# A change to a kernel

A Trainium2 kernel in Tile for eight cores. Each change is traced through the code before it is run; then its result is given, and at the end why.

## The inputs

From the reference program:

~~~python
kernel_name = 'mk_adaln_d1_jaxref_r4_8ba7d6'
~~~

The reference program's inputs, by name, type and shape, before any split over the cores:

~~~text
L0_attn_x: bfloat16 [1, 4096, 256]
L0_attn_Wq: bfloat16 [256, 256]
L0_attn_Wk: bfloat16 [256, 256]
L0_attn_Wv: bfloat16 [256, 256]
L0_attn_Wo: bfloat16 [256, 256]
L0_ffn_ln_scale: bfloat16 [256]
L0_ffn_ln_bias: bfloat16 [256]
L0_ffn_attn_w: bfloat16 [256, 256]
L0_ffn_attn_b: bfloat16 [256]
L0_ffn_gate_w: bfloat16 [8, 256]
L0_ffn_w1: bfloat16 [8, 256, 1024]
L0_ffn_b1: bfloat16 [8, 1024]
L0_ffn_w2: bfloat16 [8, 1024, 256]
L0_ffn_b2: bfloat16 [8, 256]
L0_ffn_next_w: bfloat16 [256, 256]
L0_ffn_next_b: bfloat16 [256]
L0_c: bfloat16 [1, 256]
L0_wmod: bfloat16 [256, 1536]
~~~

## The kernel

This version passes the check below.

~~~python
import numpy as np
import ml_dtypes
import concourse.bass as bass
from concourse import mybir
FP32 = mybir.dt.float32
BF16 = mybir.dt.bfloat16
ALU = mybir.AluOpType
ACT = mybir.ActivationFunctionType
ENG = mybir.EngineType
AX = mybir.AxisListType
SHIFT = 48.0
DEN_MAX, DEN_MIN = 1e35, 1e-31
SCALE = 0.25
S, D, H, HD = 4096, 256, 16, 16
def input_shard_spec():
    return {}
def _consts():
    bf = ml_dtypes.bfloat16
    inv = 1.0 / 10000.0 ** (np.arange(0, HD, 2, dtype=np.float64) / HD)
    ang = np.arange(S, dtype=np.float64)[:, None] * inv[None, :]
    cos = np.repeat(np.cos(ang), 2, axis=1).T
    sin = np.repeat(np.sin(ang), 2, axis=1).T
    ktab = np.tile(np.concatenate([cos, sin], 0), (4, 1)).astype(np.float32)
    qtab = np.zeros((8, 128, 2, 512), np.float32)
    for i in range(8):
        qtab[i, :, 0] = np.tile(cos[:, i::8], (8, 1))
        qtab[i, :, 1] = np.tile(sin[:, i::8], (8, 1))
    ident = np.eye(128, dtype=np.float32)
    pk = np.zeros((128, 256), np.float32)
    qa = np.zeros((128, 256), np.float32)
    qb = np.zeros((128, 256), np.float32)
    for g2 in range(2):
        for g in range(4):
            base = g2 * 64 + g * 16
            col = g2 * 128 + g * 32
            for d in range(16):
                pk[base + d, col + d] = 1
                pk[base + d, col + 16 + d] = 1
                qa[base + d, col + d] = 1
                qb[base + d, col + 16 + d] = 1
                if d % 2 == 0:
                    qb[base + d + 1, col + d] = -1
                    qa[base + d + 1, col + 16 + d] = 1
                else:
                    qb[base + d - 1, col + d] = 1
                    qa[base + d - 1, col + 16 + d] = -1
    perm = np.concatenate([pk, qa, qb, ident], 1).astype(bf)
    mA = np.zeros((8, 128, 128), np.float32)
    mI = np.zeros((128, 18), np.float32)
    p = np.arange(128)
    for h in range(2):
        mI[64 * h : 64 * h + 16, 0:16] = np.eye(16)
        mI[64 * h : 64 * h + 32, 16] = 1
        mI[64 * h + 32 : 64 * h + 64, 17] = 1
        for i in range(8):
            for jj in range(16):
                mA[i, 64 * h + jj] = np.where(p > 8 * jj + i, -1e30, 0.0)
    mB = np.zeros((8, 128, 1024), np.float32)
    for i in range(8):
        mB[i] = np.where(np.arange(1024)[None, :] > 8 * p[:, None] + i, -1e30, 0.0)
    ei = np.zeros((128, 2, 128), np.float32)
    for t2 in range(2):
        for e4 in range(4):
            ei[t2 * 4 + e4, t2, e4 * 32 : e4 * 32 + 32] = 1
    return ktab, qtab, perm, mA.astype(bf), mI.astype(bf), mB.astype(bf), ei.astype(bf), ident
def _pack(segs):
    units, cur, room = [], [], 512
    for kt, lo, hi in segs:
        while lo < hi:
            n = min(room, hi - lo)
            cur.append((kt, lo, lo + n))
            lo += n
            room -= n
            if room == 0:
                units.append(cur)
                cur, room = [], 512
    if cur:
        units.append(cur)
    return units
def _cols(kts, lo, hi):
    return [(kt, max(lo, 16 * kt), hi) for kt in kts]
def _last(units):
    last = {}
    for i, unit in enumerate(units):
        for _, lo, hi in unit:
            for t in range(lo // 128, (hi + 127) // 128):
                last[t] = i
    return [[t for t in range(4) if last[t] == i] for i in range(len(units))]
UNITS_A = _pack(_cols(range(32), 0, 512))
UNITS_B = _pack(
    _cols(range(16), 0, 256)
    + _cols(range(24), 256, 384)
    + _cols(
        [28, 0, 1, 2, 3, 4, 25, 31, 5, 6, 7, 26, 30, 8, 9, 10, 27, 29, 11, 12, 13, 24]
        + [14, 15, 16, 17, 18, 19, 20, 21, 22, 23],
        384, 512,
    )
)
def kernel(tc, ins, outs):
    nc = tc.nc
    out = outs[0]
    x = ins["L0_attn_x"][0]
    ktab, qtab, perm, mA, mI, mB, ei, identf = _consts()
    ktab_d = nc.inline_tensor(ktab, name="ktab_c")
    qtab_d = nc.inline_tensor(qtab, name="qtab_c")
    perm_d = nc.inline_tensor(perm, name="perm_c")
    mA_d = nc.inline_tensor(mA, name="mask_a_c")
    mI_d = nc.inline_tensor(mI, name="mask_i_c")
    mB_d = nc.inline_tensor(mB, name="mask_b_c")
    ei_d = nc.inline_tensor(ei, name="ei_c")
    idf_d = nc.inline_tensor(identf, name="identf_c")
    with (
        tc.sbuf_pool(name="const", bufs=1) as cp,
        tc.sbuf_pool(name="work", bufs=2) as wp,
        tc.sbuf_pool(name="pbuf", bufs=8) as pp,
        tc.psum_pool(name="ps_s", bufs=2) as ps_s,
        tc.psum_pool(name="ps_o", bufs=1) as ps_o,
        tc.psum_pool(name="ps_m", bufs=2) as ps_m,
        tc.manual_schedule(engines={ENG.PE, ENG.Activation, ENG.DVE}),
    ):
        early_cm = tc.sbuf_pool(name="early", bufs=1)
        ep = early_cm.__enter__()
        def psm(dt=FP32):
            return ps_m.tile([128, 512 if dt == FP32 else 1024], dt, name="m", tag="m")
        perm_t = cp.tile([128, 896], BF16, name="perm_t")
        nc.sync.dma_start(out=perm_t[:], in_=perm_d[:, :])
        pid = nc.sync.partition_id()
        ident = perm_t[:, 768:896]
        cT = cp.tile([128, 2], BF16, name="cT")
        wk_n = ep.tile([128, 2, 256], BF16, name="wk_n", tag="wkn")
        wq_n = ep.tile([128, 2, 256], BF16, name="wq_n", tag="wqn")
        wv_n = ep.tile([128, 2, 256], BF16, name="wv_n", tag="wvn")
        wmod = ep.tile([128, 2, 1536], BF16, name="wmod")
        x_own = cp.tile([128, 4, 256], BF16, name="x_own")
        qt_t = ep.tile([128, 2, 512], FP32, name="qt_t")
        mA_t = cp.tile([128, 128], BF16, name="mA_t")
        mI_t = cp.tile([128, 18], BF16, name="mI_t")
        ei_t = cp.tile([128, 2, 128], BF16, name="ei_t")
        idf = cp.tile([128, 128], FP32, name="idf")
        w1 = cp.tile([128, 8, 2, 1024], BF16, name="w1")
        b1p = cp.tile([128, 1024], BF16, name="b1p")
        b2p = cp.tile([128, 256], BF16, name="b2p")
        nbp = cp.tile([128, 256], BF16, name="nbp")
        one0 = cp.tile([128, 128], BF16, name="one0")
        lnsc = cp.tile([128, 2], BF16, name="lnsc")
        lnbi = cp.tile([128, 2], BF16, name="lnbi")
        attb = cp.tile([128, 2], BF16, name="attb")
        def ldw(t, name, eng):
            eng.dma_start(out=t[:], in_=ins[name].rearrange("(k p) d -> p k d", p=128))
        xk = ep.tile([128, 4, 256], BF16, name="xk")
        ctk = ep.tile([128, 512], FP32, name="ctk")
        wm = ins["L0_wmod"].rearrange("(k p) d -> p k d", p=128)
        nc.sync.dma_start(
            out=xk[:],
            in_=x.rearrange("(c t p) d -> c p t d", c=8, p=128)[bass.ds(pid, 1)].rearrange("c p t d -> p (c t) d"),
        )
        warm = ep.tile([128, 512], BF16, name="warm")
        nc.vector.memset(warm[:], 0.0)
        wexp = ep.tile([128, 1], FP32, name="wexp")
        nc.scalar.activation(out=wexp[:], in_=warm[:, 0:1], func=ACT.Exp)
        ldw(wk_n, "L0_attn_Wk", nc.scalar)
        nc.scalar.dma_start(out=cT[:], in_=ins["L0_c"][0, :].rearrange("(k p) -> p k", p=128))
        nc.sync.dma_start(out=wmod[:, :, 0:512], in_=wm[:, :, 0:512])
        nc.sync.dma_start(
            out=x_own[:],
            in_=x.rearrange("(t p i) d -> i p t d", i=8, p=128)[bass.ds(pid, 1)].rearrange("i p t d -> p (i t) d"),
        )
        ldw(wq_n, "L0_attn_Wq", nc.sync)
        nc.sync.dma_start(out=ctk[:], in_=ktab_d[:, bass.ds(pid * 512, 512)])
        ldw(wv_n, "L0_attn_Wv", nc.sync)
        nc.sync.dma_start(out=qt_t[:], in_=qtab_d[bass.ds(pid, 1)].rearrange("i p a n -> p (i a) n"))
        nc.sync.dma_start(out=mI_t[:], in_=mI_d[:, :])
        nc.sync.dma_start(out=mA_t[:], in_=mA_d[bass.ds(pid, 1)].rearrange("i p n -> p (i n)"))
        def late_loads():
            nc.sync.dma_start(out=wmod[:, :, 512:1536], in_=wm[:, :, 512:1536])
            nc.sync.dma_start(out=idf[:], in_=idf_d[:, :])
            nc.sync.dma_start(out=ei_t[:], in_=ei_d[:, :, :])
            nc.sync.dma_start(out=b1p[0:8, :], in_=ins["L0_ffn_b1"][:, :])
            nc.sync.dma_start(out=b2p[0:8, :], in_=ins["L0_ffn_b2"][:, :])
            nc.sync.dma_start(out=nbp[0:1, :], in_=ins["L0_ffn_next_b"].rearrange("(o d) -> o d", o=1))
            for t, n in ((lnsc, "L0_ffn_ln_scale"), (lnbi, "L0_ffn_ln_bias"), (attb, "L0_ffn_attn_b")):
                nc.sync.dma_start(out=t[:], in_=ins[n].rearrange("(k p) -> p k", p=128))
        def load_w1():
            for e in range(8):
                nc.vector.memset(w1[:, e, 0, 0:1], 0.0)
                nc.sync.dma_start(out=w1[:, e], in_=ins["L0_ffn_w1"][e].rearrange("(k p) h -> p k h", p=128))
        nhalf = cp.tile([128, 8], FP32, name="nhalf")
        nc.gpsimd.memset(nhalf[:], -0.5)
        onec = cp.tile([128, 1], BF16, name="onec")
        nc.gpsimd.memset(onec[:], 1.0)
        zer = cp.tile([128, 128], BF16, name="zer")
        nc.gpsimd.memset(zer[:], 0.0)
        ex = cp.tile([128, 2], FP32, name="ex")
        sc = cp.tile([128, 2], BF16, name="sc")
        par = cp.tile([128, 2], FP32, name="par")
        modc = cp.tile([128, 4], FP32, name="modc")
        def silu():
            nc.scalar.activation(out=ex[:], in_=cT[:], func=ACT.Exp, scale=-1.0)
            nc.vector.tensor_scalar(out=ex[:], in0=ex[:], scalar1=1.0, scalar2=None, op0=ALU.add)
            nc.vector.reciprocal(out=ex[:], in_=ex[:])
            nc.vector.tensor_mul(sc[:], cT[:], ex[:])
        def mod_cols():
            mps = ps_o.tile([128, 512], FP32, name="mps", tag="ot0")
            for m in range(4):
                for k in range(2):
                    nc.tensor.matmul(
                        mps[:, m : m + 1], lhsT=wmod[:, k, 128 * m : 128 * m + 128], rhs=sc[:, k : k + 1],
                        start=(k == 0), stop=(k == 1),
                    )
            nc.scalar.copy(out=modc[:, 0:2], in_=mps[:, 0:2])
            nc.scalar.activation(out=modc[:, 2:4], in_=mps[:, 2:4], func=ACT.Identity, bias=1.0)
        WK = ep.tile([128, 2, 512], BF16, name="WK")
        WQA = ep.tile([128, 2, 512], BF16, name="WQA")
        WQB = ep.tile([128, 2, 512], BF16, name="WQB")
        WV = ep.tile([128, 2, 256], BF16, name="WV")
        def wprep(dst, src, po, n, banks):
            for dk in range(2):
                for hf in range(2):
                    nc.tensor.matmul(
                        banks[dk][:, hf * n : hf * n + n], lhsT=src[:, hf, 128 * dk : 128 * dk + 128],
                        rhs=perm_t[:, po : po + n], start=True, stop=True,
                    )
            for dk in range(2):
                nc.scalar.copy(out=dst[:, dk, :], in_=banks[dk][:, 0 : 2 * n])
        def sbanks():
            sp = ps_s.tile([128, 2, 512], FP32, name="sp", tag="sp")
            return [sp[:, 0, :], sp[:, 1, :]]
        def rstd(mv, nt, name, pool):
            ve = pool.tile([128, nt], FP32, name="ve_" + name, tag=f"ve{nt}")
            rs = pool.tile([128, nt], FP32, name="rs_" + name, tag=f"rs{nt}")
            nc.vector.tensor_scalar(out=ve[:], in0=mv[:, :, 1], scalar1=1e-5, scalar2=None, op0=ALU.add)
            nc.gpsimd.tensor_tensor(out=rs[:], in0=ve[:], in1=nhalf[:, 0:nt], op=ALU.pow)
            return rs
        Z = {}
        def normed(src, name, key):
            st = wp.tile([128, 4, 6], FP32, name="st_" + name, tag="st4")
            mv = wp.tile([128, 4, 2], FP32, name="mv_" + name, tag="mv4")
            for t in range(2):
                nc.vector.bn_stats(out=st[:, t, :], in_=src[:, t, :])
            yield
            for t in range(2, 4):
                nc.vector.bn_stats(out=st[:, t, :], in_=src[:, t, :])
            for t in range(4):
                nc.vector.bn_aggr(out=mv[:, t, :], in_=st[:, t, :])
            rs = rstd(mv, 4, name, wp)
            yield
            z = ep.tile([128, 4, 256], BF16, name="z_" + name, tag="z4", bufs=3)
            Z[key] = z
            for t in range(4):
                nc.vector.tensor_scalar(
                    out=z[:, t, :], in0=src[:, t, :], scalar1=mv[:, t, 0:1], scalar2=rs[:, t : t + 1],
                    op0=ALU.subtract, op1=ALU.mult,
                )
                if t % 2:
                    yield
        def step(g):
            if g is not None:
                next(g, None)
        hTk = [ep.tile([128, 512], BF16, name=f"hTk{k}") for k in range(2)]
        hTo = [ep.tile([128, 512], BF16, name=f"hTo{k}") for k in range(2)]
        def transp(z, acc=False):
            if acc:
                ps = [ps_o.tile([128, 1024], BF16, name=f"zt{k}", tag=f"ot{k}") for k in range(2)]
            else:
                ps = [psm(BF16) for _ in range(2)]
            for t in range(4):
                for dk in range(2):
                    nc.tensor.transpose(
                        ps[dk][:, t * 128 : t * 128 + 128], z[:, t, 128 * dk : 128 * dk + 128], ident
                    )
            return ps
        def modulate(ps, dst):
            nc.scalar.activation(
                out=dst[0][:], in_=ps[0][:, 0:512], func=ACT.Identity, scale=modc[:, 2:3], bias=modc[:, 0:1]
            )
            nc.vector.tensor_scalar(
                out=dst[1][:], in0=ps[1][:, 0:512], scalar1=modc[:, 3:4], scalar2=modc[:, 1:2], op0=ALU.mult, op1=ALU.add
            )
        KG = [cp.tile([128, 8, 512], BF16, name=f"KG{G}") for G in range(4)]
        VG = [cp.tile([128, 8, 4, 8, 17], BF16, name=f"VG{h}") for h in range(2)]
        KS = [ep.tile([128, 512], BF16, name=f"KS{G}") for G in range(4)]
        VS = [ep.tile([128, 4, 8, 17], BF16, name=f"VS{h}") for h in range(2)]
        QT = [cp.tile([128, 2, 512], BF16, name=f"QT{G}", tag=f"QT{G}") for G in range(4)]
        def kproj(G):
            ps = psm()
            for dk in range(2):
                nc.tensor.matmul(
                    ps[:], lhsT=WK[:, dk, 128 * G : 128 * G + 128], rhs=hTk[dk][:], start=(dk == 0), stop=(dk == 1)
                )
            nc.vector.tensor_tensor(out=KS[G][:], in0=ps[:], in1=ctk[:], op=ALU.mult)
        def vproj(h, act=False):
            ps = psm()
            for t in range(4):
                for dk in range(2):
                    nc.tensor.matmul(
                        ps[:, t * 128 : t * 128 + 128], lhsT=hTk[dk][:, 128 * t : 128 * t + 128],
                        rhs=WV[:, dk, 128 * h : 128 * h + 128], start=(dk == 0), stop=(dk == 1),
                    )
            copy = nc.scalar.copy if act else nc.vector.tensor_copy
            copy(out=VS[h][:, :, :, 0:16], in_=ps[:].rearrange("p (t h d) -> p t h d", t=4, h=8))
        def share(g):
            moves = [(KG[G][:], KS[G][:]) for G in (2 * g, 2 * g + 1)]
            moves.append(
                (VG[g][:].rearrange("p c t h d -> p c (t h d)"), VS[g][:].rearrange("p t h d -> p (t h d)"))
            )
            with tc.collective(
                replica_groups=[list(range(8))], shared_outs=[m[0] for m in moves], sems=len(moves)
            ) as cc:
                incs = [
                    cc.remote_dma_broadcast_einops(dst, src, remote_sem=sem, repeat="R p f -> S p R f")
                    for sem, (dst, src) in zip(cc.sems, moves)
                ]
                for sem, inc, (dst, _) in zip(cc.sems, incs, moves):
                    cc.wait_inc(sem, inc, acquire=[dst])
        def qproj(G):
            ts = []
            for k, w in enumerate((WQA, WQB)):
                ps = psm()
                for dk in range(2):
                    nc.tensor.matmul(
                        ps[:], lhsT=w[:, dk, 128 * G : 128 * G + 128], rhs=hTo[dk][:], start=(dk == 0), stop=(dk == 1)
                    )
                tt = ep.tile([128, 512], FP32, name="tq", tag=f"tq{k}")
                nc.vector.tensor_tensor(out=tt[:], in0=ps[:], in1=qt_t[:, k, :], op=ALU.mult)
                ts.append(tt)
                yield
            tq = ep.tile([128, 512], BF16, name="tqs", tag="tqs")
            nc.vector.tensor_tensor(out=tq[:], in0=ts[0][:], in1=ts[1][:], op=ALU.add)
            for k in range(2):
                nc.vector.tensor_scalar(
                    out=QT[G][:, k, :], in0=tq[:], scalar1=par[:, k : k + 1], scalar2=None, op0=ALU.mult
                )
            yield
        for h in range(2):
            nc.gpsimd.memset(VS[h][:, :, :, 16:17], 1.0)
        nk, no = normed(xk, "xk", "k"), normed(x_own, "own", "own")
        def warm_up(n):
            ps = ps_s.tile([128, 2, 512], FP32, name="sp", tag="sp")
            for _ in range(n):
                nc.tensor.matmul(ps[:, 0, :], lhsT=warm[:, 0:128], rhs=warm[:], start=True, stop=True)
        warm_up(6)
        wprep(WK, wk_n, 0, 256, sbanks())
        warm_up(4)
        step(nk)
        step(nk)
        silu()
        step(nk)
        step(nk)
        mod_cols()
        wprep(WQA, wq_n, 256, 256, sbanks())
        warm_up(3)
        zk = transp(Z["k"])
        step(no)
        modulate(zk, hTk)
        step(no)
        wprep(WQB, wq_n, 512, 256, sbanks())
        kproj(0)
        step(no)
        step(no)
        kproj(1)
        warm_up(3)
        modulate(transp(Z["own"], acc=True), hTo)
        nc.vector.tensor_copy(out=par[:], in_=mI_t[:, 16:18])
        for _ in qproj(0):
            pass
        wprep(WV, wv_n, 768, 128, sbanks())
        vproj(0, act=True)
        q1 = qproj(1)
        next(q1)
        share(0)
        for t in (b1p, b2p, nbp, one0):
            nc.gpsimd.memset(t[:], 0.0)
        nc.gpsimd.memset(one0[0:1, :], 1.0)
        late_loads()
        GA = cp.tile([128, 256], FP32, name="GA")
        SB = cp.tile([128, 256], FP32, name="SB")
        CB1 = cp.tile([128, 256], FP32, name="CB1")
        GB = cp.tile([128, 256], FP32, name="GB")
        WOP = cp.tile([128, 2, 256], BF16, name="WOP")
        WA = cp.tile([128, 2, 256], BF16, name="WA")
        WN = cp.tile([128, 2, 256], BF16, name="WN")
        def bg_mod():
            scb = ep.tile([128, 2, 128], BF16, name="scb")
            nc.vector.tensor_copy(out=scb[:], in_=sc[:].unsqueeze(2).to_broadcast([128, 2, 128]))
            tmp = ep.tile([128, 2, 256], FP32, name="gtmp", tag="tq1")
            for i, (d0, d1) in enumerate(((GA, SB), (CB1, GB))):
                ps = psm()
                for k in range(2):
                    nc.tensor.matmul(
                        ps[:], lhsT=scb[:, k, :], rhs=wmod[:, k, 512 + 512 * i : 1024 + 512 * i],
                        start=(k == 0), stop=(k == 1),
                    )
                for j, d in enumerate((d0, d1)):
                    src = ps[:, 256 * j : 256 * j + 256]
                    if d is SB:
                        nc.vector.tensor_copy(out=d[:], in_=src)
                    elif d is CB1:
                        nc.vector.tensor_scalar(out=d[:], in0=src, scalar1=1.0, scalar2=None, op0=ALU.add)
                    else:
                        nc.vector.tensor_scalar(
                            out=tmp[:, 0, :], in0=src, scalar1=0.0, scalar2=2.0, op0=ALU.is_ge, op1=ALU.mult
                        )
                        nc.vector.tensor_scalar(
                            out=tmp[:, 1, :], in0=src, scalar1=-1.0, scalar2=None, op0=ALU.mult
                        )
                        nc.vector.tensor_tensor(out=tmp[:, 1, :], in0=tmp[:, 1, :], in1=src, op=ALU.max)
                        nc.vector.tensor_scalar(
                            out=tmp[:, 1, :], in0=tmp[:, 1, :], scalar1=0.25, scalar2=None, op0=ALU.max
                        )
                        nc.vector.scalar_tensor_tensor(
                            out=d[:], in0=tmp[:, 0, :], scalar=-1.0, in1=tmp[:, 1, :], op0=ALU.add, op1=ALU.mult
                        )
                yield
        def bg_wt(dst, src, gain):
            ps = psm(BF16)
            for k in range(2):
                for hf in range(2):
                    nc.tensor.transpose(
                        ps[:, k * 256 + hf * 128 : k * 256 + hf * 128 + 128], src[:, hf, 128 * k : 128 * k + 128], ident
                    )
            for k in range(2):
                if gain is None:
                    nc.vector.tensor_copy(out=dst[:, k, :], in_=ps[:, 256 * k : 256 * k + 256])
                else:
                    nc.vector.tensor_tensor(out=dst[:, k, :], in0=ps[:, 256 * k : 256 * k + 256], in1=gain[:], op=ALU.mult)
            yield
        attb32 = cp.tile([128, 2], FP32, name="attb32")
        lnsc32 = cp.tile([128, 2], FP32, name="lnsc32")
        avg = cp.tile([128, 128], BF16, name="avg")
        nc.gpsimd.memset(avg[:], 1.0 / 256)
        def bg_wa(src):
            nc.vector.tensor_copy(out=lnsc32[:], in_=lnsc[:])
            nc.vector.tensor_copy(out=attb32[:], in_=attb[:])
            ps = psm(BF16)
            for k in range(2):
                for hf in range(2):
                    nc.tensor.transpose(
                        ps[:, k * 256 + hf * 128 : k * 256 + hf * 128 + 128], src[:, hf, 128 * k : 128 * k + 128], ident
                    )
            wt = ep.tile([128, 2, 256], BF16, name="wa_t", tag="tqs")
            nc.vector.tensor_copy(out=wt[:].rearrange("p k n -> p (k n)"), in_=ps[:, 0:512])
            ws = ep.tile([128, 2, 256], BF16, name="wa_s", tag="tq0")
            for k in range(2):
                nc.vector.tensor_scalar(
                    out=ws[:, k, :], in0=wt[:, k, :], scalar1=lnsc32[:, k : k + 1], scalar2=None, op0=ALU.mult
                )
            yield
            pm = psm()
            for k in range(2):
                nc.tensor.matmul(pm[:, 0:256], lhsT=avg[:], rhs=ws[:, k, :], start=(k == 0), stop=(k == 1))
            for m in range(2):
                for k in range(2):
                    nc.tensor.matmul(
                        pm[:, 256 + m : 257 + m], lhsT=wt[:, k, 128 * m : 128 * m + 128], rhs=lnbi[:, k : k + 1],
                        start=(k == 0), stop=(k == 1),
                    )
            for k in range(2):
                nc.vector.tensor_tensor(out=WA[:, k, :], in0=ws[:, k, :], in1=pm[:, 0:256], op=ALU.subtract)
            nc.vector.tensor_tensor(out=attb32[:], in0=attb32[:], in1=pm[:, 256:258], op=ALU.add)
            yield
        def bg_all():
            kproj(2)
            yield
            kproj(3)
            yield
            vproj(1)
            share(1)
            load_w1()
            wo_n = ep.tile([128, 2, 256], BF16, name="wo_n", tag="wkn")
            wa_n = ep.tile([128, 2, 256], BF16, name="wa_n", tag="wqn")
            wn_n = ep.tile([128, 2, 256], BF16, name="wn_n", tag="wvn")
            ldw(wo_n, "L0_attn_Wo", nc.sync)
            ldw(wa_n, "L0_ffn_attn_w", nc.sync)
            ldw(wn_n, "L0_ffn_next_w", nc.sync)
            yield
            for G in (2, 3):
                yield from qproj(G)
            yield from bg_mod()
            yield from bg_wt(WOP, wo_n, GA)
            yield from bg_wa(wa_n)
            yield from bg_wt(WN, wn_n, None)
        def to_late():
            early_cm.__exit__(None, None, None)
            late_cm = tc.sbuf_pool(name="late", bufs=1, reuse_waits="tile")
            lp = late_cm.__enter__()
            late.append(late_cm)
            late.append(lp)
            w2 = lp.tile([128, 8, 8, 256], BF16, name="w2")
            late.append(w2)
            for e in range(8):
                nc.sync.dma_start(out=w2[:, e], in_=ins["L0_ffn_w2"][e].rearrange("(k p) d -> p k d", p=128))
            ready.append(1)
        late = []
        ready = []
        OD = [cp.tile([128, 512], FP32, name=f"OD{G}", tag=f"OD{G}") for G in range(4)]
        bgq = []
        clock = [0]
        HEAVY = 101
        def add_bg(g):
            bgq.append([clock[0] + 1, g, False])
        def bg(heavy=True):
            for ent in bgq:
                if ent[0] <= clock[0] and (heavy or not ent[2]):
                    try:
                        d = next(ent[1]) or 0
                        ent[2] = d >= 100
                        ent[0] = clock[0] + d % 100
                        return True
                    except StopIteration:
                        bgq.remove(ent)
                        return bg(heavy)
            return False
        def scores(unit, G, pr, done):
            sp = ps_s.tile([128, 2, 512], FP32, name="sp", tag="sp")
            off = 0
            offs = []
            for kt, lo, hi in unit:
                n = hi - lo
                c, kk = kt // 4, kt % 4
                diag = lo == 16 * kt
                for hh in range(2):
                    r = slice(64 * hh, 64 * hh + 64)
                    nc.tensor.matmul(
                        sp[:, hh, off : off + n], lhsT=KG[G][r, c, 128 * kk : 128 * kk + 128], rhs=QT[G][r, pr, lo:hi],
                        start=True, stop=not diag, skip_group_check=True,
                    )
                if diag:
                    for hh in range(2):
                        r = slice(64 * hh, 64 * hh + 64)
                        nc.tensor.matmul(
                            sp[:, hh, off : off + 16], lhsT=mA_t[r, :], rhs=mI_t[r, 0:16],
                            start=False, stop=True, skip_group_check=True,
                        )
                offs.append((kt, off, lo, hi))
                off += n
            pt = pp.tile([128, 2, 512], BF16, name="pt", tag="pt")
            nc.scalar.activation(out=pt[:, :, 0:off], in_=sp[:, :, 0:off], func=ACT.Exp, scale=SCALE, bias=-SHIFT)
            return (G, pr, offs, pt, done)
        def pv(ot, item):
            for n_i in range(len(item[0][2])):
                for G, pr, offs, pt, done in item:
                    kt, off, lo, hi = offs[n_i]
                    c, kk = kt // 4, kt % 4
                    for hh in range(2):
                        g = pr + 2 * hh
                        nc.tensor.matmul(
                            ot[G][32 * g : 32 * g + 17, lo:hi], lhsT=VG[G // 2][:, c, kk, 4 * (G % 2) + g, :],
                            rhs=pt[:, hh, off : off + hi - lo], start=False, stop=bool(done), skip_group_check=True,
                        )
        OT = {}
        pend = []
        def flush(hook):
            it = pend.pop(0)
            G = it[0][0]
            if G not in OT:
                OT[G] = ps_o.tile([128, 512], FP32, name=f"ot{G}", tag=f"ot{G % 2}")
                nc.tensor.matmul(
                    OT[G][:], lhsT=zer[:], rhs=QT[0][:, 0, :], start=True, stop=False, skip_group_check=True
                )
            pv(OT, it)
            done = it[0][4]
            if len(done) == 4:
                nc.vector.tensor_copy(out=OD[G][:], in_=OT[G][:])
            else:
                for t in done:
                    nc.vector.tensor_copy(out=OD[G][:, 128 * t : 128 * t + 128], in_=OT[G][:, 128 * t : 128 * t + 128])
                    hook(G, t)
        def run_pass(units, groups, rate, hook, acc=0.0):
            for unit, done in zip(units, _last(units)):
                for G in groups:
                    clock[0] += 1
                    a = scores(unit, G, 0, done)
                    while len(pend) >= (2 if clock[0] > 6 else 3):
                        flush(hook)
                    for _ in q1:
                        pass
                    acc += rate
                    if acc >= 2:
                        bg(False)
                    b = scores(unit, G, 1, done)
                    if acc >= 1:
                        acc = min(acc, 2) - 1
                        bg()
                    pend.append([a, b])
        add_bg(bg_all())
        run_pass(UNITS_A, (0, 1), 0.55, lambda G, t: None, acc=-2.0)
        X2 = [cp.tile([128, 256], FP32, name=f"X2_{t}", tag=f"X2_{t}") for t in range(4)]
        XA = [[cp.tile([128, 128], BF16, name=f"XA_{t}_{k}") for k in range(2)] for t in range(4)]
        lim = cp.tile([128, 8], FP32, name="lim")
        def post(t, fast=False):
            pt = psm()
            for G in range(4):
                nc.tensor.transpose(pt[:, 128 * G : 128 * G + 128], OD[G][:, 128 * t : 128 * t + 128], idf[:])
            ov = pt[:].rearrange("p (h d) -> p h d", d=32)
            rec = wp.tile([128, 16], FP32, name="rec")
            nc.vector.tensor_scalar(
                out=rec[:], in0=ov[:, :, 16], scalar1=DEN_MIN, scalar2=DEN_MAX, op0=ALU.max, op1=ALU.min
            )
            nc.vector.reciprocal(out=rec[:], in_=rec[:])
            on = wp.tile([128, 16, 16], BF16, name="on")
            nc.vector.tensor_tensor(
                out=on[:], in0=ov[:, :, 0:16], in1=rec[:].unsqueeze(2).to_broadcast([128, 16, 16]), op=ALU.mult
            )
            nc.vector.tensor_reduce(out=lim[:, t : t + 1], in_=ov[:, :, 16], axis=AX.X, op=ALU.max)
            nc.vector.tensor_reduce(out=lim[:, 4 + t : 5 + t], in_=ov[:, :, 16], axis=AX.X, op=ALU.min)
            yield 2
            yield from post_rest(t, on, fast)
        def post_rest(t, on, fast):
            p2 = psm(BF16)
            onf = on[:].rearrange("p h d -> p (h d)")
            for k in range(2):
                nc.tensor.transpose(p2[:, 128 * k : 128 * k + 128], onf[:, 128 * k : 128 * k + 128], ident)
            onT = wp.tile([128, 256], BF16, name="onT")
            nc.vector.tensor_copy(out=onT[:], in_=p2[:, 0:256])
            yield 1
            p3 = psm()
            for k in range(2):
                nc.tensor.matmul(
                    p3[:, 0:256], lhsT=onT[:, 128 * k : 128 * k + 128], rhs=WOP[:, k, :], start=(k == 0), stop=(k == 1)
                )
            nc.vector.tensor_tensor(out=X2[t][:], in0=p3[:, 0:256], in1=x_own[:, t, :], op=ALU.add)
            st = wp.tile([128, 6], FP32, name="st1", tag="st1")
            mv = wp.tile([128, 1, 2], FP32, name="mv1", tag="mv1")
            nc.vector.bn_stats(out=st[:], in_=X2[t][:])
            nc.vector.bn_aggr(out=mv[:, 0, :], in_=st[:])
            rs = rstd(mv, 1, f"a{t}", wp)
            y = wp.tile([128, 256], FP32, name="y")
            nc.vector.scalar_tensor_tensor(
                out=y[:], in0=X2[t][:], scalar=mv[:, 0, 0:1], in1=CB1[:], op0=ALU.subtract, op1=ALU.mult
            )
            flb = wp.tile([128, 256], BF16, name="flb")
            nc.vector.scalar_tensor_tensor(
                out=flb[:], in0=y[:], scalar=rs[:, 0:1], in1=SB[:], op0=ALU.mult, op1=ALU.add
            )
            st2 = wp.tile([128, 6], FP32, name="st2", tag="st1")
            mv2 = wp.tile([128, 1, 2], FP32, name="mv2", tag="mv1")
            nc.vector.bn_stats(out=st2[:], in_=flb[:])
            nc.vector.bn_aggr(out=mv2[:, 0, :], in_=st2[:])
            rs2 = rstd(mv2, 1, f"b{t}", wp)
            yield 2
            p4 = psm(BF16)
            for k in range(2):
                nc.tensor.transpose(p4[:, 128 * k : 128 * k + 128], flb[:, 128 * k : 128 * k + 128], ident)
            flT = wp.tile([128, 256], BF16, name="flT")
            if fast:
                nc.scalar.copy(out=flT[:], in_=p4[:, 0:256])
            else:
                nc.vector.tensor_copy(out=flT[:], in_=p4[:, 0:256])
            yield 1
            p5 = psm()
            for k in range(2):
                nc.tensor.matmul(
                    p5[:, 0:256], lhsT=flT[:, 128 * k : 128 * k + 128], rhs=WA[:, k, :], start=(k == 0), stop=(k == 1)
                )
            xa = wp.tile([128, 256], BF16, name="xa")
            nc.vector.scalar_tensor_tensor(
                out=xa[:], in0=p5[:, 0:256], scalar=rs2[:, 0:1], in1=flb[:], op0=ALU.mult, op1=ALU.add
            )
            yield 1
            p6 = [psm(BF16) for _ in range(2)]
            for k in range(2):
                nc.tensor.transpose(p6[k][:, 0:128], xa[:, 128 * k : 128 * k + 128], ident)
            for m in range(2):
                if fast and m == 0:
                    nc.scalar.activation(
                        out=XA[t][m][:], in_=p6[m][:, 0:128], func=ACT.Identity,
                        bias=attb32[:, m : m + 1],
                    )
                else:
                    nc.vector.tensor_scalar(
                        out=XA[t][m][:], in0=p6[m][:, 0:128], scalar1=attb32[:, m : m + 1],
                        scalar2=None, op0=ALU.add,
                    )
            yield HEAVY
        posts = []
        HP = [None] * 4
        def ffn1_mm(t, mh, o_all, ms=range(4)):
            e0 = 4 * (t % 2)
            for mm in ms:
                m = mh * 4 + mm
                o = o_all[:, 128 * mm : 128 * mm + 128]
                nc.tensor.matmul(
                    o, lhsT=b1p[:, 128 * m : 128 * m + 128], rhs=ei_t[:, t % 2, :], start=True, stop=False,
                    skip_group_check=True,
                )
                for e in range(4):
                    for k in range(2):
                        nc.tensor.matmul(
                            o[:, 32 * e : 32 * e + 32], lhsT=w1[:, e0 + e, k, 128 * m : 128 * m + 128],
                            rhs=XA[t][k][:, 32 * e : 32 * e + 32], start=False, stop=(k == 1), skip_group_check=True,
                        )
        def pre_ffn(t):
            yield from post(t)
            while not ready:
                yield 1
            HP[t] = late[1].tile([128, 2, 512], FP32, name=f"HP{t}", tag=f"HP{t}")
            for mh in range(2):
                for ms in ((0, 1), (2, 3)):
                    if (t, mh, ms) == (2, 1, (2, 3)):
                        return
                    ps = psm()
                    ffn1_mm(t, mh, ps, ms)
                    nc.vector.tensor_copy(
                        out=HP[t][:, mh, 128 * ms[0] : 128 * ms[0] + 256], in_=ps[:, 128 * ms[0] : 128 * ms[0] + 256]
                    )
                    yield HEAVY + (t < 2)
        def hook(G, t):
            if G == 3:
                g = pre_ffn(t) if t < 3 else post(t, fast=True)
                if t < 3:
                    add_bg(g)
                posts.append(g)
        while bgq:
            bg()
        to_late()
        run_pass(UNITS_B, (2, 3), 2.0, hook)
        while pend:
            flush(hook)
        late_cm, lp, w2 = late
        obA = lp.tile([128, 272], BF16, name="obA")
        ob = [obA[:, 0:256]] + [lp.tile([128, 256], BF16, name=f"ob{t}", tag=f"ob{t}")[:] for t in (1, 2, 3)]
        evA = lp.tile([128, 8, 272], BF16, name="evA")
        def ffn(t, lp=lp, w2=w2, ob=ob, act=False, spare=None, direct=False):
            hg = lp.tile([128, 8, 128], BF16, name="hg", tag="hg", bufs=3)
            e0 = 4 * (t % 2)
            hv = hg[:].rearrange("p m n -> p (m n)")
            def bank(dt=FP32, half=0):
                if spare is not None and dt == FP32:
                    return spare[:, 256 * half : 256 * half + 256]
                return ps_o.tile([128, 512 if dt == FP32 else 1024], dt, name="ox", tag=f"ot{t % 2}")
            if spare is not None:
                src = [HP[t][:, 0, :], HP[t][:, 1, 0:256], spare[:, 256:512]]
                ffn1_mm(t, 1, spare, (2, 3))
                yield
            elif HP[t] is not None:
                src = [HP[t][:, mh, :] for mh in range(2)]
            else:
                sp = ps_s.tile([128, 2, 512], FP32, name="sp", tag="sp")
                src = [sp[:, 0, :], psm()[:]]
                ffn1_mm(t, 0, src[0])
                yield
            for mh in range(2):
                nc.scalar.activation(
                    out=hv[:, 512 * mh : 512 * mh + (512 if len(src) == 2 or mh == 0 else 256)], in_=src[mh], func=ACT.Gelu
                )
                if len(src) == 3 and mh == 1:
                    nc.scalar.activation(out=hv[:, 768:1024], in_=src[2], func=ACT.Gelu)
                yield
                if HP[t] is None and mh == 0:
                    ffn1_mm(t, 1, src[1])
                    yield
            p6 = bank()
            copy = nc.scalar.copy if act else nc.vector.tensor_copy
            eoT = wp.tile([128, 256], BF16, name="eoT")
            for k in range(2 if direct else 0):
                nc.tensor.matmul(
                    p6[:, 128 * k : 128 * k + 128], lhsT=b2p[:, 128 * k : 128 * k + 128], rhs=ei_t[:, t % 2, :],
                    start=(k == 0), stop=False, skip_group_check=True,
                )
            if not direct:
                nc.tensor.matmul(
                    p6[:, 0:256], lhsT=ei_t[:, t % 2, :], rhs=b2p[:], start=True, stop=False, skip_group_check=True
                )
            yield
            for ms in (range(3), range(3, 5), range(5, 8)):
                for m in ms:
                    for e in range(4):
                        hge = hg[:, m, 32 * e : 32 * e + 32]
                        for k in range(2 if direct else 0):
                            nc.tensor.matmul(
                                p6[:, 128 * k + 32 * e : 128 * k + 32 * e + 32],
                                lhsT=w2[:, e0 + e, m, 128 * k : 128 * k + 128], rhs=hge,
                                start=False, stop=(m == 7), skip_group_check=True,
                            )
                        if not direct:
                            nc.tensor.matmul(
                                p6[32 * e : 32 * e + 32, 0:256], lhsT=hge, rhs=w2[:, e0 + e, m, :],
                                start=False, stop=(m == 7), skip_group_check=True,
                            )
                if ms[0] < 5:
                    yield
            if direct:
                copy(out=eoT[:], in_=p6[:, 0:256])
            else:
                eo = wp.tile([128, 256], BF16, name="eo")
                copy(out=eo[:], in_=p6[:, 0:256])
                yield
                p7 = bank(BF16)
                for k in range(2):
                    nc.tensor.transpose(p7[:, 128 * k : 128 * k + 128], eo[:, 128 * k : 128 * k + 128], ident)
                copy(out=eoT[:], in_=p7[:, 0:256])
            yield
            p8 = bank(half=1)
            nc.tensor.matmul(p8[:, 0:256], lhsT=one0[:], rhs=nbp[:], start=True, stop=False)
            for k in range(2):
                nc.tensor.matmul(
                    p8[:, 0:256], lhsT=eoT[:, 128 * k : 128 * k + 128], rhs=WN[:, k, :], start=False, stop=(k == 1)
                )
            ge = wp.tile([128, 256], FP32, name="ge")
            nc.scalar.activation(out=ge[:], in_=p8[:, 0:256], func=ACT.Gelu)
            yield
            nc.vector.tensor_tensor(out=ge[:], in0=ge[:], in1=GB[:], op=ALU.mult)
            yield
            nc.vector.tensor_tensor(out=ob[t], in0=ge[:], in1=X2[t][:], op=ALU.add)
            yield
        def gather(*moves, late=()):
            with tc.collective(
                replica_groups=[list(range(8))], shared_outs=[m[0] for m in moves], sems=len(moves)
            ) as cc:
                incs = [
                    cc.remote_dma_broadcast_einops(dst, src, remote_sem=sem, repeat="R p f -> S p R f")
                    for sem, (dst, src, _) in zip(cc.sems, moves)
                ]
                for sem, inc, (dst, _, _) in zip(cc.sems, incs, moves):
                    cc.wait_inc(sem, inc, acquire=[dst])
            for _, _, rows in moves:
                for t, e in rows:
                    (nc.scalar if t in late else nc.sync).dma_start(
                        out=out[0, 1024 * t : 1024 * t + 1024, :].rearrange("(p i) d -> p i d", i=8), in_=e
                    )
        def drain(n):
            while bgq and n:
                clock[0] += 4
                bg()
                n -= 1
        def unsafe_columns():
            u = wp.tile([128, 8], FP32, name="unsafe")
            nc.gpsimd.tensor_scalar(out=u[:, 0:4], in0=lim[:, 0:4], scalar1=DEN_MAX, scalar2=None, op0=ALU.is_gt)
            nc.gpsimd.tensor_scalar(out=u[:, 4:8], in0=lim[:, 4:8], scalar1=DEN_MIN, scalar2=None, op0=ALU.is_lt)
            nc.gpsimd.tensor_copy(out=obA[:, 256:264], in_=u[:])
            nc.gpsimd.tensor_copy(out=obA[:, 264:272], in_=u[:])
        def unsafe_sum():
            ub = wp.tile([128, 1], BF16, name="ub")
            ui = wp.tile([1, 1], mybir.dt.int32, name="ui")
            nc.vector.tensor_reduce(out=ub[:], in_=evA[:, :, 256:272], axis=AX.XY, op=ALU.max)
            pu = psm()
            nc.tensor.matmul(pu[0:1, 0:1], lhsT=ub[:], rhs=onec[:], start=True, stop=True)
            nc.vector.tensor_scalar(out=ui[:], in0=pu[0:1, 0:1], scalar1=1.0, scalar2=None, op0=ALU.min)
            return ui
        dm = ps_s.tile([128, 2, 512], FP32, name="sp", tag="sp")
        def keep_warm(n):
            for _ in range(n):
                nc.tensor.matmul(
                    dm[:, 0, :], lhsT=zer[:], rhs=QT[0][:, 0, :], start=True, stop=True, skip_group_check=True
                )
        p3 = posts[3]
        f0, f1 = [ffn(t, act=True) for t in range(2)]
        f2 = ffn(2, act=True, spare=dm[:, 1, :])
        f3 = ffn(3, act=True, direct=True)
        def go(*gens):
            for g in gens:
                next(g, None)
        keep_warm(1)
        go(p3)
        drain(100)
        go(f0, f0, f1, f1)
        go(f0, f2, f0)
        go(p3)
        go(f2, f0)
        go(p3)
        go(f0)
        unsafe_columns()
        go(f2)
        go(f1, f1, f1, f0, f1)
        go(f0)
        go(p3)
        go(f2, f1, f2)
        go(f0, f0)
        go(p3)
        go(f1, f2, f1)
        go(p3)
        go(f2)
        go(f3, f3)
        go(f1, f2)
        go(f3, f3, f3, f2, f2)
        go(f2, f3, f3, f3, f3, f3, f3)
        ev = [evA[:, :, 0:256]]
        ev += [lp.tile([128, 8, 256], BF16, name=f"ev{t}", tag=g)[:] for t, g in ((1, "ev1"), (2, "HP0"), (3, "HP1"))]
        gather(
            (evA[:], obA[:], [(0, ev[0])]), *((ev[t], ob[t], [(t, ev[t])]) for t in (1, 2, 3)), late=(2,)
        )
        ui = unsafe_sum()
        unsafe = nc.values_load(ui[0:1, 0:1], min_val=0, max_val=1)
        late_cm.__exit__(None, None, None)
        with tc.If(unsafe > 0), tc.sbuf_pool(name="exact", bufs=1) as xp:
            w2x = xp.tile([128, 8, 8, 256], BF16, name="w2x")
            for e in range(8):
                nc.sync.dma_start(out=w2x[:, e], in_=ins["L0_ffn_w2"][e].rearrange("(k p) d -> p k d", p=128))
            mB_t = xp.tile([128, 2, 512], BF16, name="mB_t")
            nc.sync.dma_start(
                out=mB_t[:], in_=mB_d[bass.ds(pid, 1)].rearrange("i p (a n) -> p (i a) n", a=2)
            )
            def exact_heads(t):
                onx = xp.tile([128, 16, 16], BF16, name="onx", tag="onx", bufs=2)
                for h in range(16):
                    G, g = divmod(h, 4)
                    r = slice(64 * (g // 2), 64 * (g // 2) + 64)
                    lq = QT[G][r, g % 2, 128 * t : 128 * t + 128]
                    mx = xp.tile([128, 4], FP32, name="mx", tag="mx", bufs=2)
                    nm = xp.tile([128, 1], FP32, name="nm", tag="nm", bufs=2)
                    def masked(j):
                        sp = ps_s.tile([128, 2, 512], FP32, name="sp", tag="sp")
                        for k in range(2):
                            nc.tensor.matmul(
                                sp[:, k, :], lhsT=lq, rhs=KG[G][r, 2 * j + k, :], start=True, stop=True,
                                skip_group_check=True,
                            )
                        if j < t:
                            return sp
                        sm = xp.tile([128, 2, 512], FP32, name="sm", tag="sm", bufs=2)
                        nc.vector.tensor_tensor(out=sm[:], in0=sp[:], in1=mB_t[:], op=ALU.add)
                        return sm
                    for j in range(t + 1):
                        nc.vector.tensor_reduce(out=mx[:, j : j + 1], in_=masked(j)[:], axis=AX.XY, op=ALU.max)
                    nc.vector.tensor_reduce(out=nm[:], in_=mx[:, 0 : t + 1], axis=AX.X, op=ALU.max)
                    nc.vector.tensor_scalar(out=nm[:], in0=nm[:], scalar1=-SCALE, scalar2=None, op0=ALU.mult)
                    po = ps_o.tile([128, 512], FP32, name="pox", tag=f"ot{h % 2}")
                    for j in range(t + 1):
                        pe = pp.tile([128, 2, 512], BF16, name="pt", tag="pt")
                        nc.scalar.activation(out=pe[:], in_=masked(j)[:], func=ACT.Exp, scale=SCALE, bias=nm[:, 0:1])
                        pf = pe[:].rearrange("p a n -> p (a n)")
                        pst_ = psm(BF16)
                        for m in range(8):
                            nc.tensor.transpose(
                                pst_[:, 128 * m : 128 * m + 128], pf[:, 128 * m : 128 * m + 128], ident
                            )
                        pT = pp.tile([128, 2, 512], BF16, name="pt", tag="pt")
                        nc.vector.tensor_copy(out=pT[:].rearrange("p a n -> p (a n)"), in_=pst_[:])
                        for m in range(8):
                            nc.tensor.matmul(
                                po[:, 0:17], lhsT=pT[:, m // 4, 128 * (m % 4) : 128 * (m % 4) + 128],
                                rhs=VG[h // 8][:, 2 * j + m // 4, m % 4, h % 8, :], start=(j == 0 and m == 0),
                                stop=(j == t and m == 7),
                            )
                    rx = xp.tile([128, 1], FP32, name="rx", tag="rx", bufs=2)
                    nc.vector.reciprocal(out=rx[:], in_=po[:, 16:17])
                    nc.vector.tensor_scalar(
                        out=onx[:, h, :], in0=po[:, 0:16], scalar1=rx[:, 0:1], scalar2=None, op0=ALU.mult
                    )
                return onx
            for t in range(4):
                HP[t] = None
                for _ in post_rest(t, exact_heads(t), False):
                    pass
                obx = xp.tile([128, 256], BF16, name="obx", tag="obx", bufs=2)
                evx = xp.tile([128, 8, 256], BF16, name="evx", tag="evx", bufs=2)
                for _ in ffn(t, lp=xp, w2=w2x, ob={t: obx[:]}):
                    pass
                gather((evx[:], obx[:], [(t, evx[:])]))
~~~

## The check

Each version is built for the chip and then run in the instruction-level simulator with its race detector on. The run must end, and the outputs must be finite and agree with the reference within bounds. A version can fail by a data race, a semaphore race, a deadlock, NaN or inf, wrong values, a read of memory that it has not written, or a refusal by the build. The simulator fills memory that was never written with NaN and refuses most reads of bytes that still belong to an earlier tile. Tile gives a tile its slot at its first write; tiles of one tag take their slots in the order in which the code first writes them, while other ready work may be reordered; a deadlock over slots is found when the kernel is built.

## Change 1, to the kernel above

~~~diff
--- before.py
+++ after.py
@@ -545,7 +545,8 @@
                         g = pr + 2 * hh
                         nc.tensor.matmul(
                             ot[G][32 * g : 32 * g + 17, lo:hi], lhsT=VG[G // 2][:, c, kk, 4 * (G % 2) + g, :],
-                            rhs=pt[:, hh, off : off + hi - lo], start=False, stop=bool(done), skip_group_check=True,
+                            rhs=pt[:, hh, off : off + hi - lo], start=(G >= 2 and kt == lo == 0), stop=bool(done),
+                            skip_group_check=True,
                         )
         OT = {}
         pend = []
@@ -553,10 +554,13 @@
             it = pend.pop(0)
             G = it[0][0]
             if G not in OT:
-                OT[G] = ps_o.tile([128, 512], FP32, name=f"ot{G}", tag=f"ot{G % 2}")
-                nc.tensor.matmul(
-                    OT[G][:], lhsT=zer[:], rhs=QT[0][:, 0, :], start=True, stop=False, skip_group_check=True
-                )
+                if G < 2:
+                    OT[G] = ps_o.tile([128, 512], FP32, name=f"ot{G}", tag=f"ot{G}")
+                    nc.tensor.matmul(
+                        OT[G][:], lhsT=zer[:], rhs=QT[0][:, 0, :], start=True, stop=False, skip_group_check=True
+                    )
+                else:
+                    OT[G] = OT[G - 2]
             pv(OT, it)
             done = it[0][4]
             if len(done) == 4:
~~~

### Trace

1. The diff, in order.
   - Hunk 1, `pv`: `start` goes from `False` to `(G >= 2 and kt == lo == 0)`. It touches the bits of the PSUM banks behind tags `ot0` and `ot1`.
   - Hunk 2, `flush`: for G 0 and 1 the tile and the zeroing matmul stay, and the tag is still `ot0`/`ot1`. For G 2 and 3 no tile is made and no zeroing matmul is issued; `OT[2]` is the tile of `OT[0]`, and `OT[3]` that of `OT[1]`.

2. First pass. With G 0 or 1, `G >= 2` is false, so every `pv` matmul keeps `start=False` behind the full-bank matmul on `zer`. That matmul writes 128 partitions by 512 columns with zeros and sets the bits. Pass A is numerically unchanged.

3. Order at the seam. After the last trips of pass A, `pend` holds two items: G 0 last unit and G 1 last unit. Trip 1 of pass B (G=2, unit 0) scores, sees `len(pend) >= 2` and flushes the G 0 item, then appends. Trip 2 (G=3) flushes the G 1 item. Trip 3 (G=2, unit 1) flushes the first G 2 item, and only there is `OT[2] = OT[0]` bound. So all writes of G 0 are issued before the first write of G 2.

4. Is `OD[0]` fully copied out by then? In UNITS_A a key tile kt covers columns 16*kt to 512. Column block 0 is last touched at kt 7, block 1 at kt 15, block 2 at kt 23 and block 3 at kt 31, so each block appears in some `done` and the last unit holds t=3. The line `nc.vector.tensor_copy(out=OD[G][:, 128 * t : 128 * t + 128], in_=OT[G][...])` is issued within the flush of trip 1, ahead of the G 2 writes.

5. What makes PE wait for that copy? Formerly the slot release did. Now it is a write after a read inside one tile. The first G 2 write covers columns 0:256, while the last copy reads 384:512 of the same bank; an address-only dependency would miss this pair, and a bank conflict would follow. Tile, however, orders any two engines on the same bank within a tensor, so PE waits for the DVE read although the columns differ. Later writes follow on PE, whose matmuls start and complete in program order.

6. Where does `kt == lo == 0` hold in UNITS_B? The first segment is (0, 0, 256), with n = 256 and room 512, so it is not split. Next comes (1, 16, 256), n = 240, room 16; then (2, 32, 48) closes unit 0, and (2, 48, 256) opens unit 1. Later segments of kt 0 have lo 256 or at least 384. So the flag is set on exactly one segment, the first one of unit 0.

7. Do the four head groups clear one another? For n_i = 0 the loop visits pr 0 with hh 0 and 1, then pr 1 with hh 0 and 1: g = 0, 2, 1, 3. The outputs are partitions 0:17, 64:81, 32:49 and 96:113. By the Trainium skill's PSUM page, a first matmul clears the bits of the whole 2 KiB bank, but only on the 32-partition quadrants it writes. M=17 rounds to 32 from a base of 32*g: one quadrant each. Each quadrant is started once, before its n_i = 1 matmul.

8. Stale sums of G 0. Columns 0:256 are overwritten by the starting matmul. kt 1 then adds on 16:256, where the bits are set. Columns 256:384 have clear bits and old data. Their first visitor is kt 0 with lo 256, without start, which overwrites and sets the bits; kt 1 to 23 add. A unit boundary that splits the range does not matter, since the decision is taken per column.

9. Columns 384:512 begin out of order with kt 28: (28, 448, 512). The bits are clear, so 448:512 is overwritten. Then kt 0 from 384 overwrites 384:448 and adds on 448:512. Middle trips such as kt 25 (lo 400) and kt 31 (lo 496) add onto set bits. The last one, kt 23 from 384, adds. No product is lost and no G 0 value survives.

10. Partitions 32g+17 to 32g+31. The copy into `OD[2]` reads all 128 partitions, and `post` transposes all of them with `idf`. Who writes them? `zer` in pass A wrote 0, and no `pv` output names them. The start clears bits and not data, so they remain 0 in the shared tile. Had a fresh tile been taken, these would be unwritten; reuse of the tile closes that.

11. Could the simulator object to reading bytes whose bit was cleared? `mod_cols` already does this: the start for column m+1 clears the bit of column m in the same bank, and `nc.scalar.copy(out=modc[:, 0:2], in_=mps[:, 0:2])` reads both. The rule that cleared bytes keep readable data covers it, so the suspicion ends there.

12. Slot lifetime. Tag `ot0` has bufs=1. Tiles of tags `ot0`/`ot1` after `OT[0]`/`OT[1]` come only from `bank()` in `ffn` and from `pox` in the exact branch, all after `while pend: flush(hook)`. `bg_all`, `pre_ffn` and `post` take PSUM from `psm`. No tile with the tag is written between the passes, so the longer life blocks nobody. The first `ox` waits for the last OD copies of G 2 or 3, as it did behind the former `ot2`/`ot3`.

13. Cycle check. PE at the first G 2 `pv` waits for the DVE copy of `OD[0]`. That copy waits only for the G 0 `pv` matmuls, earlier on PE. Nothing ahead of it on DVE needs later PE work: the drained `bgq` items were traced with their matmuls before it. No cycle.

14. Mid-pass reads. In pass B, `done` blocks are copied when their columns are finished; t=0 and t=1 end after kt 15 of the first group. Later `pv` writes go to 256 and above in the same bank, ordered by the bank rule as in step 5. The `start` value never recurs to clear bits while a block is half summed.

15. Weighing. No fault was found. The riskiest new access is the first G 2 write into a bank that DVE is still reading for `OD[0]`, along with the unwritten rows 17:32 of each quadrant. The first is closed by same-bank serialisation within the tile, the second by the `zer` matmul kept for `G < 2`. The accumulation relies on bits cleared per bank and quadrant by one start each, which the segment order honours. The forecast is that the version will pass.

Verdict before the run: it passes the check (chance of passing: 90 in 100).

### Result

The version passed the check.

## Why change 1 passed

A near version read memory that it had not written, or went out of bounds:

~~~text
concourse.bass_interp.WorkerFailure: Worker process crashed during simulation: 1 (exit code 1), 2 (exit code 1), 3 (exit code 1), 4 (exit code 1), 5 (exit code 1), 6 (exit code 1), 7 (exit code 1), 8 (exit code 1)
Worker 1 raised RuntimeError: Attempt to read data for psum tensor ot2_1859 (id: 109) accessed memory that's potentially conflicting with
- ot0_464 (line 557, id: 28)
(The other workers' errors are in this exception's `raised`, and on stderr.)
~~~

From that version to this one:

~~~diff
--- before.py
+++ after.py
@@ -555,9 +555,11 @@
             G = it[0][0]
             if G not in OT:
-                OT[G] = ps_o.tile([128, 512], FP32, name=f"ot{G}", tag=f"ot{G % 2}")
                 if G < 2:
+                    OT[G] = ps_o.tile([128, 512], FP32, name=f"ot{G}", tag=f"ot{G}")
                     nc.tensor.matmul(
                         OT[G][:], lhsT=zer[:], rhs=QT[0][:, 0, :], start=True, stop=False, skip_group_check=True
                     )
+                else:
+                    OT[G] = OT[G - 2]
             pv(OT, it)
             done = it[0][4]
~~~

The place that could most easily have broken is rows 32g+17 to 32g+31 of each quadrant. Every `pv` matmul writes `ot[G][32 * g : 32 * g + 17, lo:hi]`, so 15 rows per quadrant are never written by the attention products. The copies into `OD[G]` nevertheless read `OT[G][:, 128 * t : 128 * t + 128]`, all 128 partitions.

In the kernel before the change, the `zer` matmul wrote the whole tile for every G. Here it remains for `G < 2` only, and `OT[G] = OT[G - 2]` keeps those zeros inside the same tile.

The near version made a fresh tile for G 2 and 3 and skipped that matmul. Its message names a read of `ot2_1859` conflicting with `ot0_464`: the unwritten rows still belonged to the earlier tile. The read is most likely the `OD` copy; the message does not name it. The only lines that differ are the tile call moved under `G < 2` and the alias.

The sums hold because `kt == lo == 0` is true for one segment, (0, 0, 256). Its four matmuls each clear one quadrant of the bank, by the Trainium skill's PSUM page. Bits are cleared and data kept, so the first later write to each remaining column overwrites the sums of G 0 or 1. Same-bank ordering within the tile keeps PE behind the DVE copy.

The trace in hindsight. The forecast was right. Step 10 decided it: it found the unwritten rows, named the `zer` write that covers them, and noted that with a fresh tile "these would be unwritten", which is what the near version's message shows.

Step 14 is false where it says "t=0 and t=1 end after kt 15 of the first group" and "Later `pv` writes go to 256 and above". Block 0 ends at kt 7 (column 112 on), in unit 2; block 1 ends at kt 15, in unit 4. After the copy of block 0, writes still go to columns 128:256. The bank order it cites covers those too, so nothing changes.

The result settles the doubts of steps 5, 11 and 12 for the simulator; a chip was not run.

To carry over. When a zeroing matmul over a PSUM tile is dropped in favour of a start flag, check that every row the evacuation reads is written in that same tile, and that one start per bank and quadrant comes before all other writes of the group.
